# A change to a kernel

A Trainium2 kernel in raw Bass. Each change is traced through the code before it is run; then its result is given, and at the end why.

## The kernel

This version passes the check below. Parts that the changes do not touch are left out, as marked.

~~~python
# ... lines 1 to 10 stand in the diff
P = 128
B, T, D = 32, 256, 128
PAIRS = B // 2
TOK = 2 * T
TILES = TOK // P
EPS = 1e-5
H, G, HD = 16, 4, 8
QB = 8
NB = T // QB
KROWS = G * HD
# ... lines 21 to 25 left out
GROUPS = 4
# ... lines 27 to 29 left out
ALL_GROUPS = GROUPS * PAIRS
# ... lines 31 to 34 left out
NE, NG, TOPK, TOPG, ROUTE_SCALE = 16, 4, 4, 2, 2.5
# ... lines 36 to 40 left out
SG = 2
BATCHES = 32
HB = 6
# ... lines 44 to 52 stand in the diff
    ("wo_x", (P, G * D)), ("e_near", (SQ * HD, SUBS * T)), ("e_far", (SQ * HD, SUBS * T)), ("wg_t", (P, NE)), ("w1_t", (P, NE * P)),
    ("w3_t", (P, NE * P)), ("w2_t", (P, NE * P)), ("b1_r", (1, NE * P)), ("b3_c", (P, NE)), ("b2_r", (WROWS, D)),
    ("one_of", (BPARTS, BPARTS)), ("c_t", (P, 2 * B)), ("wmod", (P, 2 * 6 * D)), ("win_t", (P, 2 * DI)),
# ... lines 56 to 58 left out
    ("ident", (P, P)), ("mask_d", (P, G * QB)), ("sel_r", (P, P)), ("tie", (P, NG * NG)), ("sel_d", (P, 2 * 32)),
]
def build(nc, dram, out, q_rows, w_rows_d, dt_rows, bc_rows):
    ctx = ExitStack()
    with ctx:
        def sb(name, shape, dt=F32):
            return ctx.enter_context(nc.sbuf_tensor(name, shape, dt))
        def sem(name):
            return ctx.enter_context(nc.semaphore(name))
        bank = [ctx.enter_context(nc.psum_tensor(f"bank{k}", [P, 512], F32)) for k in range(8)]
# ... lines 69 to 92 left out
        tie = sb("tie", [P, NG * NG])
        mod = sb("mod", [P, 12, B])
        zero64 = sb("zero64", [P, NE])
# ... lines 96 to 135 left out
        work = sb("work", [P, HB * TOK + RING * 2 * TOK])
        def cut(lo, n):
            return work[:, lo:lo + n]
# ... lines 139 to 142 left out
        hb = [cut(k * TOK, TOK) for k in range(HB)]
        ring = [cut((HB + 2 * k) * TOK, 2 * TOK).rearrange("p (r t) -> p r t", r=2) for k in range(RING)]
        conv_s, conv_t = step[:, 0, :], step[:, 2, :]
# ... lines 146 to 166 stand in the diff
        a_h, b_h, n_h, f_h = sem("a_h"), sem("b_h"), sem("n_h"), sem("f_h")
        LN_A = ln_buffers("a", xn_a, a_h)
        LN_B = ln_buffers("b", xn_b, b_h)
# ... lines 170 to 201 left out
        a_s, a_max, a_exp, a_t, a_tc, a_pv, a_ao, a_inv, a_dg, a_r, a_on = (
            sem("a_" + n) for n in ("s", "max", "exp", "t", "tc", "pv", "ao", "inv", "dg", "r", "on"))
        a_wo, a_y, a_back, a_res = (sem("a_" + n) for n in ("wo", "y", "back", "res"))
        m_logit, m_exp, m_ch, m_wt, m_cp, m_out = (sem("m_" + n) for n in ("logit", "exp", "ch", "wt", "cp", "out"))
        m_in = [sem(f"m_in{k}") for k in range(WB)]
        m_g, m_t, m_a, m_u, m_b, m_p, m_w2 = (sem("m_" + n) for n in ("g", "t", "a", "u", "b", "p", "w2"))
# ... lines 208 to 214 left out
        s_in = [sem(f"s_in{k}") for k in range(RING)]
        s_da, s_dbx, s_h, s_hc, s_y, s_g, s_yv = (sem("s_" + n) for n in ("da", "dbx", "h", "hc", "y", "g", "yv"))
# ... lines 217 to 223 left out
        def tile(ap, t):
            return ap[:, t * P:(t + 1) * P]
        def tokens(ap):
# ... lines 227 to 261 stand in the diff
        LAST_AT = {
            1: dict(
                m_store_sync=187, s_rows_sync=345, s_rows_in_sync=[348, 352, 351, 354],
                s_store_sync=[340, 345], f_store_sync=527, a_back_tensor=150, m_weights_tensor=186,
                m_back_tensor=276, s_turned_tensor=293, s_in_x_tensor=[298, 317],
                s_step_tensor=[330, 331], s_rows_tensor=335, s_in_z_tensor=[398, 412],
                f_out_tensor=494, f_back_tensor=507, f_turned_tensor=519, f_mix_tensor=523,
                f_end_tensor=528, b_norm_scalar=157, b_turned_scalar=159, m_weights_scalar=188,
# ... lines 270 to 277 stand in the diff
                f_root_gpsimd=500,
            ),
            2: dict(
                s_rows_sync=354, s_rows_in_sync=[361, 365, 365, 368], s_store_sync=[347, 354],
                a_back_tensor=150, b_turned_tensor=159, m_weights_tensor=177, m_back_tensor=309,
                s_turned_tensor=311, s_in_x_tensor=[328, 334], s_step_tensor=[344, 345],
                s_rows_tensor=349, s_in_z_tensor=[393, 395], f_out_tensor=504, f_back_tensor=505,
                f_turned_tensor=519, f_mix_tensor=520, f_end_tensor=528, b_turned_scalar=159,
                m_weights_scalar=179, m_end_scalar=299, s_norm_scalar=313, s_turned_scalar=319,
                s_conv_scalar=[331, 339], s_step_scalar=[346, 347], s_rows_scalar=353,
                s_z_scalar=[393, 396], f_out_scalar=508, f_turned_scalar=521, f_norm_scalar=519,
                f_mix_scalar=525, a_end_vector=151, m_end_vector=305, s_stats_vector=306,
                s_conv_vector=[[329, 329, 330, 330], [335, 336, 338, 340]], s_silu_vector=[332,
                340], s_step_vector=[345, 355], s_zgate_vector=[390, 398], s_end_vector=[442, 498],
                f_res_vector=508, f_stats_vector=508, f_end_vector=526, s_root_gpsimd=307,
# ... lines 293 to 301 stand in the diff
            ),
        }
# ... lines 304 to 307 left out
        FREE_LAG = dict(
            m_gate_tensor=1, m_up_tensor=2, m_down_tensor=8, m_tanh_scalar=2, m_up_vector=3,
            m_silu_vector=2, m_weigh_gpsimd=4, m_fetch_sync=-3,
        )
        LATE_SCAN = {1: (364, 24), 2: (375, 27), 3: (388, 27)}
        LATE_LAG = dict(
# ... lines 314 to 338 left out
        def ups_before(st):
            lag = EXPERT + AT["m_up_tensor"]
            return max(0, min(FREE, (st - 1 - lag) // EVERY + 1))
# ... lines 342 to 354 left out
        def gap(at):
            return -((EXPERT + AT["m_gate_tensor"] - 1 - at) // EVERY)
        GAP = dict(back=gap(AT["m_back_tensor"]), turned=gap(AT["s_turned_tensor"]), x=[gap(at) for at in AT["s_in_x_tensor"]],
                   step=gap(AT["s_step_tensor"][1]), rows=gap(AT["s_rows_tensor"]), out=gap(AT["f_out_tensor"]),
                   z=[gap(at) for at in AT["s_in_z_tensor"]])
# ... lines 360 to 363 left out
        def batch_due(name, st):
            p, rest = divmod(st - SCAN - AT[name], STEPS)
            if rest in BATCH_AT and 0 <= p < PAIRS - len(LAST_AT):
                return p, BATCH_AT.index(rest)
            return next(((p, at.index(st - LATE_LAG[name])) for p, at in LATE_AT.items() if st - LATE_LAG[name] in at), None)
        def groups_valued(st):
            return max(0, min(ALL_GROUPS, (st - 1 - AT["a_values_tensor"]) // GROUP_STEPS + 1))
        def ln_stats_vector(dve, L, x, p):
            if p:
                dve.wait_ge(L["s_xn"], p)
            for t in range(TILES):
                last = nc.vector.bn_stats(L["st"][:, t, :], x[:, t, :])
            last.then_inc(L["s_st"], 1)
            dve.wait_ge(L["s_st"], p + 1)
            for t in range(TILES):
# ... lines 379 to 406 stand in the diff
                last = nc.scalar.activation(L["xn"][:, t, :], x[:, t, :], ACT.Identity, bias=L["nw"][:, t:t + 1],
                                            scale=L["rstd"][:, t:t + 1])
            last.then_inc(L["s_xn"], 1)
        def ln_tensor(pe, L, dst, p):
            pe.wait_ge(L["s_xn"], p + 1)
            for t in range(TILES):
                last = nc.tensor.transpose(tile(dst, t), L["xn"][:, t, :], ident[:, :])
            last.then_inc(L["s_tr"], 1)
        def ln_out_scalar(act, L, p, shift, scale, src, h):
            act.wait_ge(L["s_tr"], p + 1)
# ... lines 417 to 419 left out
            last.then_inc(L["s_h"], 1)
# ... lines 421 to 428 left out
        def a_turned_tensor(pe, p, st):
            if groups_valued(st):
                pe.wait_ge(a_on, groups_valued(st))
# ... lines 432 to 473 left out
        def a_store_sync(sp, p):
# ... lines 475 to 480 left out
        def a_scatter_sync(sp, p, b, k, j):
# ... lines 482 to 486 left out
            for r in range(2):
                t0 = b * T + r * (T // 2) + SQ * Q_SUBS * k
                rows = q_rows[t0:t0 + SQ * Q_SUBS, :]
                lo = 64 * r + KROWS + HD * j
                sp.dma_start(q_all[lo:lo + HD, subs, H * j:H * (j + 1)],
                             rows.rearrange("(x a) (d h) -> a d x h", a=SQ, h=H)[j]).then_inc(qa_in[Q_PIECES * b + k], 16)
                own = q_all[64 * r + HD * j:64 * r + HD * (j + 1), subs, :].rearrange("p x (a h) -> p (x a) h", h=H)
                heads = slice(j * (H // G), (j + 1) * (H // G))
                sp.dma_start(own[:, :, heads],
                             rows.rearrange("t (d h) -> d t h", h=H)[:, :, heads]).then_inc(qg_in[Q_PIECES * b + k], 16)
        def a_spread_sync(sp, p, b, q):
# ... lines 498 to 501 left out
            for r in range(2):
                sp.dma_start(ke_k[r][:, q * KE_SUBS:(q + 1) * KE_SUBS, :],
                             half(k_t[p % 2], b).unsqueeze(1).broadcast_to([KROWS, KE_SUBS, T])).then_inc(ke_in[q], 16)
# ... lines 505 to 519 stand in the diff
                        x = x0 + 2 * k + h
                        last = nc.tensor.matmul(bank[r][64 * h:64 * h + 64, k * T:(k + 1) * T], q_all[64 * r:64 * r + QROWS, x, :],
                                                ke_q[r][:, x, :], start=True, stop=True)
                    if k:
                        last.then_inc(a_s, 1)
        def a_max_vector(dve, n):
            c = n % CHUNKS
            dve.wait_ge(a_s, n + 1)
            nc.vector.tensor_reduce(nmax[:, 2 * c:2 * c + 2], bank[n % 2][:, :].rearrange("p (k t) -> p k t", k=2),
                                    AX_X, ALU.max, negate=True).then_inc(a_max, 1)
        def a_exp_scalar(act, n):
            c = n % CHUNKS
            act.wait_ge(a_max, n + 1)
            if n >= 2:
                act.wait_ge(a_t, n - 1)
            for k in range(2):
                i = 2 * c + k
                last = nc.scalar.activation(probs[:, n % 2, k, :], bank[n % 2][:, k * T:(k + 1) * T], ACT.Exp,
# ... lines 538 to 554 stand in the diff
            p, g = divmod(n, GROUPS)
            pe.wait_ge(a_tc, CPG * (n + 1))
            if n:
                pe.wait_ge(a_on, n)
# ... lines 559 to 577 left out
        def a_values_scalar(act, n):
            act.wait_ge(a_pv, n + 1)
            if n:
                act.wait_ge(a_on, n)
            nc.scalar.activation(ao_raw[:, :], bank[3][:, :], ACT.Copy).then_inc(a_ao, 1)
        def a_inverse_vector(dve, n):
            cols = slice(BPG * (n % GROUPS), BPG * (n % GROUPS + 1))
            dve.wait_ge(a_exp, CPG * (n + 1))
            nc.vector.reciprocal(rinv[:, cols], rsum[:, cols]).then_inc(a_inv, 1)
            dve.wait_ge(a_inv, n + 1)
            if n:
                dve.wait_ge(a_r, n)
# ... lines 590 to 597 stand in the diff
            dve.wait_ge(a_r, n + 1)
            if n >= 2 and n % 2 == 0:
                dve.wait_ge(a_wo, n // 2)
            cols = slice(BPG * QB * (n % 2), BPG * QB * (n % 2 + 1))
            by_query = "p (t g) -> p t g"
            nc.vector.tensor_tensor(ao[:, :, cols].rearrange("p g t -> p t g"), ao_raw[:, :].rearrange(by_query, g=G),
                                    bank[3][:, :].rearrange(by_query, g=G), ALU.mult).then_inc(a_on, 1)
        def a_out_tensor(pe, p, b):
            pe.wait_ge(a_on, GROUPS * p + 2 * (b + 1))
# ... lines 607 to 617 left out
        def a_back_tensor(pe, p):
# ... lines 619 to 623 left out
        def a_end_vector(dve, p):
# ... lines 625 to 628 left out
            nc.vector.tensor_tensor(x1[:, p % 2, :, :], x_in[:, :, :], tokens(bank[3]), ALU.add).then_inc(a_res, 1)
        def b_stats_vector(dve, p):
            dve.wait_ge(a_res, p + 1)
            ln_stats_vector(dve, LN_B, x1[:, p % 2, :, :], p)
        def b_turned_tensor(pe, p):
            pe.wait_ge(a_res, p + 1)
            ln_tensor(pe, LN_B, bank[3], p)
        def b_norm_scalar(act, p):
            act.wait_ge(a_back, p + 1)
            ln_norm_scalar(act, LN_B, x1[:, p % 2, :, :], p)
        def b_turned_scalar(act, p):
# ... lines 640 to 642 left out
        def m_logits_tensor(pe, p):
# ... lines 644 to 647 left out
        def m_logits_scalar(act, p):
            act.wait_ge(m_logit, p + 1)
            if p:
                act.wait_ge(m_ch, ROUTE_STEPS * p)
            nc.scalar.activation(gate[:, :, :].rearrange("p t e -> p (t e)"), bank[3][:, 0:TILES * NE], ACT.Exp,
                                 scale=-1.0).then_inc(m_exp, 1)
        def m_route_vector(dve, p, k):
            if k == 0:
                dve.wait_ge(m_exp, p + 1)
                if p:
                    dve.wait_ge(m_wt, p)
# ... lines 659 to 688 stand in the diff
            elif k == 9:
                nc.vector.scalar_tensor_tensor(masked[:, :, :].rearrange(flat_e, g=NG), open_, -1.0,
                                               masked[:, :, :].rearrange(flat_e, g=NG), ALU.add, ALU.add).then_inc(m_ch, 1)
            elif k == 10:
                for t in range(TILES):
                    last = nc.vector.max(top8[:, t, :], masked[:, t, :])
# ... lines 695 to 722 stand in the diff
                pe.wait_ge(a_on, groups_valued(st))
            for t in range(TILES):
                last = nc.tensor.transpose(tile(bank[3], t)[0:WROWS, :], we[:, t, :], ident[:, :])
            last.then_inc(m_wt, 1)
        def m_weights_scalar(act, p):
# ... lines 728 to 732 left out
        def m_store_sync(sp, p):
# ... lines 734 to 738 left out
        def m_fetch_sync(sp, p, e):
# ... lines 740 to 744 left out
            sp.dma_start(w_bc[:, n % WB, :], w_rows_d[e:e + 1, :].broadcast_to([P, TOK])).then_inc(m_in[n % WB], 16)
# ... lines 746 to 756 left out
        def m_gate_tensor(pe, p, e):
# ... lines 758 to 760 left out
            if n >= FREE:
                pe.wait_ge(a_exp, ALL_CHUNKS)
                pe.wait_ge(m_b, FREE)
                pe.wait_ge(m_a, n)
            else:
                m_gate_waits_tensor(pe, n)
# ... lines 767 to 772 stand in the diff
                pe.wait_ge(n_h, (n - GAP["turned"]) // NE + 1)
            for h in range(NH):
                if n >= GAP["x"][h] and (n - GAP["x"][h]) % NE == 0:
# ... lines 776 to 780 left out
            if n >= GAP["out"] and (n - GAP["out"]) % NE == 0:
                pe.wait_ge(f_y, (n - GAP["out"]) // NE + 1)
# ... lines 783 to 790 stand in the diff
            if n:
                act.wait_ge(m_a, n)
            nc.scalar.activation(th[:, :], gate_bank(n)[:, :], ACT.Tanh, scale=0.5).then_inc(m_t, 1)
        def m_silu_vector(dve, p, e):
# ... lines 795 to 798 left out
            nc.vector.scalar_tensor_tensor(zh[:, n % 3, :], th[:, :], 1.0, gate_bank(n)[:, :], ALU.add, ALU.mult).then_inc(m_a, 1)
        def m_up_tensor(pe, p, e, st):
            n = NE * p + e
            if n < FREE:
                pe.wait_ge(a_exp, min(st // 8, ALL_CHUNKS // 2 - 1) * 2 + 1)
            else:
                pe.wait_ge(a_exp, ALL_CHUNKS)
            if n:
                pe.wait_ge(m_b, n)
            nc.tensor.matmul(up_bank(n)[:, :], w3_t[:, e, :], h_b[:, p % 2, :], start=True, stop=True).then_inc(m_u, 1)
        def m_up_vector(dve, p, e):
            n = NE * p + e
            dve.wait_ge(m_u, n + 1)
            dve.wait_ge(m_a, n + 1)
            nc.vector.scalar_tensor_tensor(zh[:, n % 3, :], up_bank(n)[:, :], b3_c[:, e:e + 1], zh[:, n % 3, :],
                                           ALU.add, ALU.mult).then_inc(m_b, 1)
        def m_weigh_gpsimd(pool, p, e):
            n = NE * p + e
            pool.wait_ge(m_b, n + 1)
            pool.wait_ge(m_in[n % WB], 16 * (n // WB + 1))
            nc.gpsimd.tensor_tensor(zh[:, n % 3, :], zh[:, n % 3, :], w_bc[:, n % WB, :], ALU.mult).then_inc(m_p, 1)
# ... lines 820 to 823 left out
        def m_end_scalar(act, p):
# ... lines 825 to 829 left out
        def m_back_tensor(pe, p):
            pe.wait_ge(b_y, p + 1)
            pe.wait_ge(m_a, experts_by(GAP["back"], p))
# ... lines 833 to 835 left out
        def m_end_vector(dve, p):
# ... lines 837 to 839 left out
            nc.vector.tensor_tensor(x_b[:, p % 2, :, :], x1[:, p % 2, :, :], tokens(bank[4]), ALU.add).then_inc(b_x, 1)
        def s_stats_vector(dve, p):
            dve.wait_ge(b_x, p + 1)
            ln_stats_vector(dve, LN_S, x_b[:, p % 2, :, :], p)
        def s_norm_scalar(act, p):
# ... lines 845 to 848 left out
        def s_turned_tensor(pe, p):
            pe.wait_ge(b_x, p + 1)
            pe.wait_ge(m_a, experts_by(GAP["turned"], p))
# ... lines 852 to 856 left out
        def s_in_x_tensor(pe, p, h):
            pe.wait_ge(n_h, p + 1)
            pe.wait_ge(m_a, experts_by(GAP["x"][h], p))
# ... lines 860 to 862 left out
        def s_in_z_tensor(pe, p, h):
            pe.wait_ge(m_a, experts_by(GAP["z"][h], p))
# ... lines 865 to 871 left out
        def s_conv_vector(dve, p, h, back):
            a, x = (ap.rearrange("p (b t) -> p b t", b=2) for ap in (conv_s, bank[4][:, :]))
            if back == 0:
# ... lines 875 to 879 left out
                nc.vector.tensor_scalar(a, x, conv_w[:, h, KC - 1:KC], conv_b[:, h:h + 1], ALU.mult, ALU.add).then_inc(s_cv, 1)
            else:
                dve.wait_ge(s_cv, KC * (2 * p + h) + back)
                nc.vector.scalar_tensor_tensor(a[:, :, back:], x[:, :, 0:T - back], conv_w[:, h, KC - 1 - back:KC - back],
                                               a[:, :, back:], ALU.mult, ALU.add).then_inc(s_cv, 1)
# ... lines 885 to 891 left out
        def s_silu_vector(dve, p, h):
# ... lines 893 to 898 left out
            nc.vector.scalar_tensor_tensor(x_conv(p, h), conv_t, 1.0, conv_s, ALU.add, ALU.mult).then_inc(s_xc, 1)
        def s_step_tensor(pe, p, h):
            pe.wait_ge(s_xc, NH * (p + 1))
            pe.wait_ge(m_a, experts_by(GAP["step"], p))
# ... lines 903 to 913 left out
        def s_step_vector(dve, p, h):
# ... lines 915 to 919 left out
            nc.vector.tensor_tensor(dt_x[h], dt_s[h], x_conv(p, h), ALU.mult).then_inc(s_dtx_p, 1)
        def s_rows_tensor(pe, p):
            pe.wait_ge(s_dt, NH * (p + 1))
            pe.wait_ge(m_a, experts_by(GAP["rows"], p))
# ... lines 924 to 935 left out
        def s_zgate_vector(dve, p, h):
# ... lines 937 to 939 left out
            nc.vector.scalar_tensor_tensor(z_gate[:, h, :], gz_t[h], 1.0, bank[4][:, :], ALU.add, ALU.mult).then_inc(s_zg, 1)
# ... lines 941 to 944 left out
        def s_zero_last_vector(dve):
            dve.wait_ge(m_b, NE * PAIRS)
            nc.vector.memset(segments(bank[1][:, :])[:, :, 0:1], 0.0).then_inc(s_z1, 1)
        def s_rows_sync(sp, p):
# ... lines 949 to 953 left out
        def s_store_sync(sp, p, h):
            sp.wait_ge(s_dtx_p, 2 * p + h + 1)
            if p:
                for k in range(RING):
                    sp.wait_ge(s_in[k], 16 * FETCHES // RING * (p - 1) + 16 * FETCHES // RING // 2 * (h + 1))
# ... lines 959 to 964 left out
        def s_rows_in_sync(sp, p, k):
# ... lines 966 to 973 left out
            sp.dma_start(bc[:, k, :], bc_rows[8 * k:8 * k + 8, :].unsqueeze(0).broadcast_to([DC, P // DC, TOK])).then_inc(bc_in[k], 16)
# ... lines 975 to 988 left out
        def s_fetch_sync(sp, p, n):
# ... lines 990 to 996 left out
            sp.dma_start(ring[n % RING].rearrange("p r t -> p (r t)"),
                         dt_rows[DC * j:DC * (j + 1), :].unsqueeze(1).broadcast_to([DC, P // DC, 2 * TOK])).then_inc(s_in[n % RING], 16)
        def landed(p, n):
            return 16 * (FETCHES // RING * p + n // RING + 1)
# ... lines 1001 to 1003 left out
        def s_rows_copy_scalar(act, p, s):
# ... lines 1005 to 1007 left out
            elif s == 0:
                act.wait_ge(a_tc, ALL_CHUNKS)
            else:
                act.wait_ge(m_a, NE * PAIRS)
            nc.scalar.activation(c_bank[s][:, :], bc[:, SG + s, :], ACT.Copy).then_inc(s_c, 1)
        def s_decay_scalar(act, p, m):
            n, j, s = batch(m)
# ... lines 1015 to 1036 stand in the diff
            dve.wait_ge(s_dbx, at + 1)
            dve.wait_ge(s_da, at + 1)
            nc.vector.tensor_tensor_scan(hb[at % HB], decay_bank(p, m)[:, :], hb[at % HB], 0.0, ALU.mult, ALU.add).then_inc(s_h, 1)
        def s_read_gpsimd(pool, p, m):
            at = BATCHES * p + m
            pool.wait_ge(s_h, at + 1)
            if m in (0, 4):
                pool.wait_ge(bc_in[SG + batch(m)[2]], 16 * (p + 1))
            nc.gpsimd.tensor_tensor(hb[at % HB], hb[at % HB], bc[:, SG + batch(m)[2], :], ALU.mult).then_inc(s_hc, 1)
        def s_read_vector(dve, p, m):
            s = batch(m)[2]
            at = BATCHES * p + m
            dve.wait_ge(s_h, at + 1)
            if m in (0, 4, 8):
                dve.wait_ge(s_c, copies(p, m))
            nc.vector.tensor_tensor(hb[at % HB], hb[at % HB], c_bank[s][:, :], ALU.mult).then_inc(s_hd, 1)
        def s_sum_tensor(pe, p, m):
# ... lines 1054 to 1066 left out
            last.then_inc(s_y, 1)
        def s_end_vector(dve, p, h):
            dve.wait_ge(s_zg, 2 * p + h + 1)
            dve.wait_ge(s_y, BATCHES // 4 * p + BATCHES // 8 * (h + 1))
            nc.vector.scalar_tensor_tensor(z_gate[:, h, :], z_gate[:, h, :], 0.5, bank[7][:, :], ALU.mult, ALU.mult).then_inc(s_g, 1)
            dve.wait_ge(s_g, 2 * p + h + 1)
            nc.vector.scalar_tensor_tensor(z_gate[:, h, :], x_conv(p, h), d_par[:, h:h + 1], z_gate[:, h, :],
                                           ALU.mult, ALU.add).then_inc(s_yv, 1)
        def f_out_tensor(pe, p):
            pe.wait_ge(s_yv, NH * (p + 1))
            pe.wait_ge(m_a, experts_by(GAP["out"], p))
# ... lines 1078 to 1090 left out
        def f_back_tensor(pe, p, st):
            pe.wait_ge(f_y, p + 1)
            if groups_valued(st):
                pe.wait_ge(a_on, groups_valued(st))
            back_tensor(y_x, bank[3], f_bk)
        def f_res_vector(dve, p):
            dve.wait_ge(f_bk, 2 * p + 1)
            nc.vector.tensor_tensor(x_b[:, p % 2, :, :], x_b[:, p % 2, :, :], tokens(bank[3]), ALU.add).then_inc(f_x3, 1)
        def f_stats_vector(dve, p):
# ... lines 1100 to 1104 left out
        def f_turned_tensor(pe, p):
            pe.wait_ge(f_x3, p + 1)
            pe.wait_ge(a_on, groups_valued(place("f_turned_tensor", p)))
# ... lines 1108 to 1127 left out
        def f_end_vector(dve, p):
            dve.wait_ge(f_bk, 2 * p + 2)
            nc.vector.tensor_tensor(x_b[:, p % 2, :, :], x_b[:, p % 2, :, :], tokens(bank[3]), ALU.add).then_inc(f_x, 1)
        def f_store_sync(sp, p):
            sp.wait_ge(f_x, p + 1)
            sp.dma_start(out[p].rearrange("(t q) d -> q t d", q=P), x_b[:, p % 2, :, :]).then_inc(o_out[p % 2], 16)
        def step_sync(sp, st):
# ... lines 1135 to 1142 left out
            if p is not None:
                if p:
                    sp.wait_ge(a_res, p)
                sp.wait_ge(a_xn, before("x_a_sync", st))
# ... lines 1147 to 1227 left out
            p = due("a_back_tensor", st)
            if p is not None:
                a_back_tensor(pe, p)
            p = due("b_turned_tensor", st)
            if p is not None:
                b_turned_tensor(pe, p)
            p = due("m_logits_tensor", st)
            if p is not None:
                m_logits_tensor(pe, p)
            p = due("m_weights_tensor", st)
            if p is not None:
                m_weights_tensor(pe, p, st)
            p = due("m_back_tensor", st)
# ... lines 1241 to 1359 left out
        def step_vector(dve, st):
# ... lines 1361 to 1379 left out
            n = group_due(AT["a_scale_vector"], st)
            if n is not None:
                a_scale_vector(dve, n)
            p = due("a_stats_vector", st)
# ... lines 1384 to 1386 left out
            p = due("a_end_vector", st)
            if p is not None:
                a_end_vector(dve, p)
            p = due("b_stats_vector", st)
            if p is not None:
                b_stats_vector(dve, p)
            for k in range(ROUTE_STEPS):
                p = due("m_route_vector", st, k)
                if p is not None:
                    m_route_vector(dve, p, k)
            p = due("m_end_vector", st)
            if p is not None:
                m_end_vector(dve, p)
            p = due("s_stats_vector", st)
            if p is not None:
                s_stats_vector(dve, p)
# ... lines 1403 to 1454 left out
        def b1_parts_vector(dve, k):
# ... lines 1456 to 1471 left out
            elif k < 8:
                dve.wait_ge(b1_step, 5)
                part = (b1_p, b1_m, b1_l)[k - 5]
                nc.vector.tensor_scalar(part, part, one_of[:, k - 5:k - 4], None, ALU.mult).then_inc(b1_step, 1)
            elif k == 8:
                dve.wait_ge(b1_step, 8)
                nc.vector.tensor_tensor(b1_p, b1_p, b1_m, ALU.add).then_inc(b1_step, 1)
            else:
                dve.wait_ge(b1_step, 9)
                nc.vector.tensor_tensor(b1_p, b1_p, b1_l, ALU.add).then_inc(b1_done, 1)
# ... lines 1482 to 1499 left out
        def setup_vector(dve):
# ... lines 1501 to 1503 left out
            nc.vector.tensor_scalar(b2_r, b2_r, 2.0, None, ALU.mult).then_inc(b2_done, 1)
            dve.wait_ge(s_nega, 1)
            nc.vector.tensor_scalar(neg_a[:, :], neg_a[:, :], -1.0, None, ALU.mult).then_inc(s_setv, 1)
        B1_AT = [24 + 8 * k for k in range(10)]
        SETUP, LATE = AT["a_query_tensor"] + 2, AT["m_logits_tensor"] - 1
        with nc.Block() as block:
# ... lines 1510 to 1538 left out
            def _(dve):
# ... lines 1540 to 1544 left out
                for m in range(12):
# ... lines 1546 to 1550 left out
                    else:
                        nc.vector.tensor_scalar(sgn, src, 0.0, 2.0, ALU.is_ge, ALU.mult).then_inc(s_modv, 1)
# ... lines 1553 to 1617 left out
def kernel(**inputs):
# ... lines 1619 to 1622 left out
    one = np.float32
# ... lines 1624 to 1643 left out
    tie = np.tile((j[None, :] < j[:, None]).astype(one).reshape(1, -1), (P, 1))
# ... lines 1645 to 1662 left out
    for name, shape in IN_SHAPES:
# ... lines 1664 to 1674 left out
~~~

## The check

Each version is built for the chip and then run in the instruction-level simulator with its race detector on. The run must end, and the outputs must be finite and agree with the reference within bounds. A version can fail by a data race, a semaphore race, a deadlock, NaN or inf, wrong values, a read of memory that it has not written, or a refusal by the build. The simulator fills memory that was never written with NaN and refuses most reads of bytes that still belong to an earlier tile.

## Change 1, to the kernel above

~~~diff
--- before.py
+++ after.py
@@ -1,10 +1,10 @@
 import itertools
+import math
 from contextlib import ExitStack
 import concourse.bass as bass
 from concourse import mybir
 F32 = mybir.dt.float32
 BF16 = mybir.dt.bfloat16
-I32 = mybir.dt.int32
 ALU = mybir.AluOpType
 ACT = mybir.ActivationFunctionType
 AX_X = mybir.AxisListType.X
@@ -44,9 +44,6 @@
 XSLOTS = 3
 RING = 4
 FETCHES = DI // DC
-ROOT_SEED = 0x5F3759DF
-ROOT_STEPS = 3
-ROOT_MARKS = 3 + 4 * ROOT_STEPS
 SA, CA, GA, SB, CB, GB = range(6)
 IN_SHAPES = [
     ("x", (PAIRS, TOK, D)), ("wq_t", (P, P)), ("wk_t", (P, KROWS)), ("wv_t", (P, KROWS)),
@@ -146,21 +143,28 @@
         dt_s = [step[:, 0, :], step[:, 2, :]]
         dt_x = [step[:, 1, :], step[:, 0, :]]
         gz_t = [step[:, 2, :], step[:, 1, :]]
+        def route(lo, *shape):
+            ap = bank[3][:, lo:lo + math.prod(shape)]
+            if len(shape) == 1:
+                return ap
+            if len(shape) == 2:
+                return ap.rearrange("p (a b) -> p a b", b=shape[1])
+            return ap.rearrange("p (a b c) -> p a b c", b=shape[1], c=shape[2])
         gate = sb("gate", [P, TILES, NE])
         score = sb("score", [P, TILES, NE])
         masked = sb("masked", [P, TILES, NE])
         picked = sb("picked", [P, TILES, NE])
-        equal = sb("equal", [P, TILES, NE])
         prefix = sb("prefix", [P, TILES, NE])
-        top8 = sb("top8", [P, TILES, 8])
-        few = sb("few", [P, TILES])
         gmax = sb("gmax", [P, TILES, NG])
         beats = sb("beats", [P, TILES, NG, NG])
-        ties = sb("ties", [P, TILES, NG, NG])
-        grank = sb("grank", [P, TILES, NG])
+        gate_p, ties_p, equal_p, picked_p = (route(64 * k, TILES, NE) for k in range(4))
+        ties = route(64, TILES, NG, NG)
+        gmax_p, open_p = (route(256 + 16 * k, TILES, NG) for k in range(2))
+        top8 = route(288, TILES, 8)
+        few = route(320, TILES)
         we = sb("we", [P, TILES, WROWS])
         def ln_buffers(name, xn, s_done):
-            return dict(st=sb("st_" + name, [P, TILES, 6]), mv=sb("mv_" + name, [P, TILES, 2]), sd=sb("sd_" + name, [P, TILES]),
+            return dict(st=sb("st_" + name, [P, TILES, 6]), mv=sb("mv_" + name, [P, TILES, 2]),
                         rstd=sb("rstd_" + name, [P, TILES]), nw=sb("nw_" + name, [P, TILES]), xn=xn,
                         s_st=sem(name + "_st"), s_mv=sem(name + "_mv"), s_nw=sem(name + "_nw"), s_rstd=sem(name + "_rstd"),
                         s_xn=sem(name + "_xn"), s_tr=sem(name + "_tr"), s_h=s_done)
@@ -227,35 +231,34 @@
             return ap.rearrange("p (t d) -> p t d", t=TILES)
         STEPS = 4 * CHUNKS
         LAST_PAIR, FREE_PAIR = PAIRS - 1, PAIRS - 2
-        ROUTE_STEPS, EXPERT, EVERY = 21, 192, 8
+        ROUTE_STEPS, EXPERT, EVERY = 20, 192, 8
         SCAN = 388
         GROUP_STEPS = 4 * CPG
         FIRST, LAST = -101, STEPS * (PAIRS - 1) + 535
         AT = dict(
             a_out_tensor=[77, 144], a_out_scalar=[77, 146], s_end_vector=[449, 503],
             a_spread_sync=[[-24, -26, -7, 5], [19, 35, 48, 69]], a_scatter_sync=[[-18, 10], [40,
-            68]], x_a_sync=-108, x_res_sync=104, a_store_sync=-33, m_store_sync=179,
-            m_fetch_sync=-8, s_rows_sync=376, s_rows_in_sync=[378, 391, 386, 380],
+            68]], x_a_sync=-108, x_res_sync=104, a_store_sync=-33, m_store_sync=183,
+            m_fetch_sync=-9, s_rows_sync=376, s_rows_in_sync=[378, 391, 386, 380],
             s_store_sync=[372, 374], s_fetch_sync=-12, f_store_sync=539, m_gate_tensor=1,
             m_up_tensor=5, m_down_tensor=11, a_turn_tensor=[6, 9], a_values_tensor=39,
             a_inverse_tensor=41, s_sum_tensor=6, a_turned_tensor=-47, a_keys_tensor=-40,
             a_values_in_tensor=-35, a_query_tensor=-32, f_end_tensor=530, a_back_tensor=148,
-            b_turned_tensor=157, m_logits_tensor=165, m_weights_tensor=178, m_back_tensor=326,
+            b_turned_tensor=157, m_logits_tensor=165, m_weights_tensor=181, m_back_tensor=326,
             s_turned_tensor=341, s_in_x_tensor=[347, 357], s_step_tensor=[367, 367],
             s_rows_tensor=372, s_in_z_tensor=[391, 396], f_out_tensor=507, f_back_tensor=510,
             f_turned_tensor=524, f_mix_tensor=527, s_decay_scalar=-1, m_tanh_scalar=3,
             a_turn_scalar=[9, 12], a_exp_scalar=[3, 5], a_values_scalar=42, a_norm_scalar=-51,
             a_turned_scalar=-42, a_keys_scalar=-39, a_values_in_scalar=-34, a_query_scalar=-29,
-            b_norm_scalar=158, b_turned_scalar=161, m_logits_scalar=167, m_weights_scalar=179,
+            b_norm_scalar=158, b_turned_scalar=161, m_logits_scalar=167, m_weights_scalar=182,
             m_end_scalar=324, s_norm_scalar=337, s_turned_scalar=344, s_conv_scalar=[351, 361],
             s_step_scalar=[367, 370], s_rows_scalar=373, s_z_scalar=[392, 399], f_out_scalar=510,
             f_turned_scalar=525, f_norm_scalar=524, f_mix_scalar=527, s_scan_vector=1,
             a_max_vector=[2, 3], m_up_vector=6, m_silu_vector=3, a_inverse_vector=34,
-            a_scale_vector=45, a_stats_vector=-89, a_end_vector=149, b_stats_vector=152,
-            m_route_vector=[167, 167, 167, 167, 169, 169, 169, 169, 170, 170, 170, 171, 172, 172,
-            173, 173, 174, 174, 174, 178, 178], m_end_vector=327, s_stats_vector=328,
+            a_scale_vector=45, a_stats_vector=-82, a_end_vector=149, b_stats_vector=152,
+            m_route_vector=[174, 174, 174, 175, 175, 175, 175, 176, 176, 176, 177, 177, 177, 177, 178, 178, 178, 178, 179, 179], m_end_vector=327, s_stats_vector=328,
             s_conv_vector=[[348, 352, 352, 352], [359, 360, 360, 360]], s_silu_vector=[357, 364],
-            s_zgate_vector=[392, 399], f_res_vector=512, f_stats_vector=519, f_end_vector=532,
+            s_zgate_vector=[392, 399], f_res_vector=512, f_stats_vector=512, f_end_vector=532,
             s_read_gpsimd=4, m_weigh_gpsimd=8, s_input_gpsimd=-3, a_root_gpsimd=-81,
             b_root_gpsimd=154, s_root_gpsimd=328, f_root_gpsimd=521, s_step_vector=[368, 372],
         )
@@ -270,8 +273,7 @@
                 m_end_scalar=282, s_norm_scalar=294, s_turned_scalar=294, s_conv_scalar=[315, 329],
                 s_step_scalar=[334, 334], s_rows_scalar=342, s_z_scalar=[401, 417],
                 f_out_scalar=498, f_turned_scalar=528, f_norm_scalar=523, f_mix_scalar=528,
-                a_end_vector=152, m_route_vector=[166, 168, 169, 170, 170, 170, 175, 175, 177, 177,
-                178, 179, 179, 180, 181, 182, 184, 184, 185, 186, 186], m_end_vector=281,
+                a_end_vector=152, m_route_vector=[166, 168, 169, 170, 170, 170, 175, 175, 177, 177, 178, 179, 179, 180, 181, 182, 184, 184, 185, 186], m_end_vector=281,
                 s_stats_vector=283, s_conv_vector=[[303, 308, 308, 310], [323, 324, 325, 325]],
                 s_silu_vector=[314, 325], s_step_vector=[333, 340], s_zgate_vector=[405, 419],
                 s_end_vector=[418, 480], f_res_vector=506, f_stats_vector=512, s_root_gpsimd=285,
@@ -293,9 +295,9 @@
                 f_root_gpsimd=515,
             ),
             3: dict(
-                f_store_sync=534, a_back_tensor=149, b_turned_tensor=157, m_weights_tensor=178,
+                f_store_sync=534, a_back_tensor=149, b_turned_tensor=157, m_weights_tensor=181,
                 s_rows_tensor=373, f_out_tensor=504, f_turned_tensor=523, f_end_tensor=530,
-                b_turned_scalar=165, m_weights_scalar=180, m_end_scalar=323, s_norm_scalar=331,
+                b_turned_scalar=165, m_weights_scalar=182, m_end_scalar=323, s_norm_scalar=331,
                 f_out_scalar=511, f_turned_scalar=523, f_norm_scalar=521, a_end_vector=151,
                 s_silu_vector=[352, 360], s_step_vector=[364, 367], s_end_vector=[449, 500],
                 f_stats_vector=514,
@@ -379,28 +381,13 @@
                 last = nc.vector.bn_aggr(L["mv"][:, t, :], L["st"][:, t, :])
             last.then_inc(L["s_mv"], 1)
         def ln_root_gpsimd(pool, L, p):
-            v, y, t, n = L["sd"][:, :], L["rstd"][:, :], L["nw"][:, :], ROOT_MARKS * p
             pool.wait_ge(L["s_mv"], p + 1)
             if p:
                 pool.wait_ge(L["s_xn"], p)
-            nc.gpsimd.tensor_scalar(v, L["mv"][:, :, 1], EPS, None, ALU.add).then_inc(L["s_nw"], 1)
-            pool.wait_ge(L["s_nw"], n + 1)
-            nc.gpsimd.tensor_scalar(y.bitcast(I32), v.bitcast(I32), -0.5, float(ROOT_SEED), ALU.mult, ALU.add).then_inc(L["s_nw"], 1)
-            n += 2
-            for k in range(ROOT_STEPS):
-                pool.wait_ge(L["s_nw"], n)
-                nc.gpsimd.tensor_tensor(t, v, y, ALU.mult).then_inc(L["s_nw"], 1)
-                pool.wait_ge(L["s_nw"], n + 1)
-                nc.gpsimd.tensor_tensor(t, t, y, ALU.mult).then_inc(L["s_nw"], 1)
-                pool.wait_ge(L["s_nw"], n + 2)
-                nc.gpsimd.tensor_scalar(t, t, -0.5, 1.5, ALU.mult, ALU.add).then_inc(L["s_nw"], 1)
-                pool.wait_ge(L["s_nw"], n + 3)
-                nc.gpsimd.tensor_tensor(y, y, t, ALU.mult).then_inc(L["s_nw"], 1)
-                n += 4
-            pool.wait_ge(L["s_nw"], n)
-            nc.gpsimd.tensor_tensor(t, y, L["mv"][:, :, 0], ALU.mult).then_inc(L["s_nw"], 1)
-            pool.wait_ge(L["s_nw"], n + 1)
-            nc.gpsimd.tensor_scalar(t, t, -1.0, None, ALU.mult).then_inc(L["s_rstd"], 1)
+            nc.gpsimd.tensor_scalar(L["rstd"][:, :], L["mv"][:, :, 1], EPS, -0.5, ALU.add, ALU.pow).then_inc(L["s_nw"], 1)
+            pool.wait_ge(L["s_nw"], p + 1)
+            nc.gpsimd.scalar_tensor_tensor(L["nw"][:, :], L["mv"][:, :, 0], -1.0, L["rstd"][:, :], ALU.mult,
+                                           ALU.mult).then_inc(L["s_rstd"], 1)
         def ln_norm_scalar(act, L, x, p):
             act.wait_ge(L["s_rstd"], p + 1)
             for t in range(TILES):
@@ -505,15 +492,15 @@
         def a_scores_tensor(pe, n, st):
             p, c = divmod(n, CHUNKS)
             b, x0 = c // (CHUNKS // 2), 2 * (c % (CHUNKS // 2))
+            if ups_before(st):
+                pe.wait_ge(m_b, ups_before(st))
+            if n:
+                pe.wait_ge(a_exp, n)
             if x0 % Q_SUBS == 0:
                 pe.wait_ge(qa_in[Q_PIECES * b + x0 // Q_SUBS], 16 * QB * (p + 1))
                 pe.wait_ge(qg_in[Q_PIECES * b + x0 // Q_SUBS], 16 * QB * (p + 1))
             if x0 % KE_SUBS == 0:
                 pe.wait_ge(ke_in[x0 // KE_SUBS], 32 * (2 * p + b + 1))
-            if n:
-                pe.wait_ge(a_exp, n)
-            if ups_before(st):
-                pe.wait_ge(m_b, ups_before(st))
             for k in range(2):
                 for r in range(2):
                     for h in range(2):
@@ -538,17 +525,17 @@
                                             bias=nmax[:, i:i + 1], accum_out=rsum[:, i:i + 1])
             last.then_inc(a_exp, 1)
         def a_turn_tensor(pe, n):
-            pe.wait_ge(a_exp, n + 1)
             if n:
                 pe.wait_ge(a_tc, n)
+            pe.wait_ge(a_exp, n + 1)
             for kh in range(2):
                 for k in range(2):
                     last = nc.tensor.transpose(tile(bank[2], 2 * kh + k), probs[:, n % 2, k, kh * P:(kh + 1) * P], ident[:, :])
             last.then_inc(a_t, 1)
         def a_turn_scalar(act, n):
-            act.wait_ge(a_t, n + 1)
             if n % CPG == 0 and n:
                 act.wait_ge(a_pv, n // CPG)
+            act.wait_ge(a_t, n + 1)
             by_head = probs_t[:, n % CPG, :, :, :].rearrange("p k i (r c) -> p (k i) r c", r=H // G)
             nc.scalar.activation(by_head, bank[2][:, :].rearrange("p (x c r) -> p x r c", x=4, r=H // G), ACT.Copy).then_inc(a_tc, 1)
         def a_values_tensor(pe, n):
@@ -590,8 +577,8 @@
             nc.vector.tensor_tensor(dg[:, :, :], rinv[:, cols].unsqueeze(2).broadcast_to([P, BPG, G * QB]),
                                     mask_d[:, :].unsqueeze(1).broadcast_to([P, BPG, G * QB]), ALU.mult).then_inc(a_dg, 1)
         def a_inverse_tensor(pe, n):
+            pe.wait_ge(a_ao, n + 1)
             pe.wait_ge(a_dg, n + 1)
-            pe.wait_ge(a_ao, n + 1)
             nc.tensor.matmul(bank[3][:, :], sel_r[:, :], dg[:, :, :].rearrange("p i c -> p (i c)"), start=True,
                              stop=True).then_inc(a_r, 1)
         def a_scale_vector(dve, n):
@@ -659,30 +646,32 @@
             if ROUTE_STEPS * p + k:
                 dve.wait_ge(m_ch, ROUTE_STEPS * p + k)
             by_group = [P, TILES, NG, NG]
-            other, own = gmax[:, :, :].unsqueeze(2).broadcast_to(by_group), gmax[:, :, :].unsqueeze(3).broadcast_to(by_group)
+            other, own = gmax[:, :, :].unsqueeze(2).broadcast_to(by_group), gmax_p.unsqueeze(3).broadcast_to(by_group)
             flat_g, flat_e = "p t j i -> p t (j i)", "p t (g k) -> p (t g) k"
-            open_ = grank[:, :, :].rearrange("p t g -> p (t g)").unsqueeze(2).broadcast_to([P, TILES * NG, NE // NG])
+            open_ = open_p.rearrange("p t g -> p (t g)").unsqueeze(2).broadcast_to([P, TILES * NG, NE // NG])
             fourth = top8[:, :, TOPK - 1:TOPK].broadcast_to([P, TILES, NE])
-            few_e = few[:, :].unsqueeze(2).broadcast_to([P, TILES, NE])
+            few_e = few.unsqueeze(2).broadcast_to([P, TILES, NE])
             if k == 0:
-                nc.vector.tensor_scalar(gate[:, :, :], gate[:, :, :], 1.0, None, ALU.add).then_inc(m_ch, 1)
+                nc.vector.tensor_scalar(gate_p, gate[:, :, :], 1.0, None, ALU.add).then_inc(m_ch, 1)
             elif k == 1:
-                nc.vector.reciprocal(score[:, :, :], gate[:, :, :]).then_inc(m_ch, 1)
+                nc.vector.reciprocal(score[:, :, :], gate_p).then_inc(m_ch, 1)
             elif k == 2:
-                nc.vector.tensor_reduce(gmax[:, :, :], score[:, :, :].rearrange("p t (g k) -> p t g k", g=NG), AX_X,
-                                        ALU.max).then_inc(m_ch, 1)
+                by_member = score[:, :, :].rearrange("p t (g k) -> p t g k", g=NG)
+                nc.vector.tensor_reduce(gmax[:, :, :], by_member, AX_X, ALU.max)
+                nc.vector.tensor_reduce(gmax_p, by_member, AX_X, ALU.max).then_inc(m_ch, 1)
             elif k == 3:
                 nc.vector.tensor_tensor(beats[:, :, :, :], other, own, ALU.is_gt)
-                nc.vector.tensor_tensor(ties[:, :, :, :], other, own, ALU.is_equal).then_inc(m_ch, 1)
+                nc.vector.tensor_tensor(ties, other, own, ALU.is_equal).then_inc(m_ch, 1)
             elif k == 4:
-                nc.vector.tensor_tensor(ties[:, :, :, :].rearrange(flat_g), ties[:, :, :, :].rearrange(flat_g),
-                                        tie[:, :].unsqueeze(1).broadcast_to([P, TILES, NG * NG]), ALU.mult).then_inc(m_ch, 1)
+                nc.vector.tensor_tensor(ties_p, ties_p, tie[:, :].unsqueeze(1).broadcast_to([P, TILES, NG * NG]),
+                                        ALU.mult).then_inc(m_ch, 1)
             elif k == 5:
-                nc.vector.tensor_tensor(beats[:, :, :, :], beats[:, :, :, :], ties[:, :, :, :], ALU.add).then_inc(m_ch, 1)
+                nc.vector.tensor_tensor(beats[:, :, :, :].rearrange(flat_g), beats[:, :, :, :].rearrange(flat_g), ties_p,
+                                        ALU.add).then_inc(m_ch, 1)
             elif k == 6:
-                nc.vector.tensor_reduce(grank[:, :, :], beats[:, :, :, :], AX_X, ALU.add).then_inc(m_ch, 1)
+                nc.vector.tensor_reduce(open_p, beats[:, :, :, :], AX_X, ALU.add).then_inc(m_ch, 1)
             elif k == 7:
-                nc.vector.tensor_scalar(grank[:, :, :], grank[:, :, :], TOPG - 0.5, None, ALU.is_lt).then_inc(m_ch, 1)
+                nc.vector.tensor_scalar(open_p, open_p, TOPG - 0.5, None, ALU.is_lt).then_inc(m_ch, 1)
             elif k == 8:
                 nc.vector.tensor_tensor(masked[:, :, :].rearrange(flat_e, g=NG), score[:, :, :].rearrange(flat_e, g=NG), open_,
                                         ALU.mult).then_inc(m_ch, 1)
@@ -695,28 +684,27 @@
                 last.then_inc(m_ch, 1)
             elif k == 11:
                 nc.vector.tensor_tensor(picked[:, :, :], masked[:, :, :], fourth, ALU.is_gt)
-                nc.vector.tensor_tensor(equal[:, :, :], masked[:, :, :], fourth, ALU.is_equal).then_inc(m_ch, 1)
+                nc.vector.tensor_tensor(equal_p, masked[:, :, :], fourth, ALU.is_equal).then_inc(m_ch, 1)
             elif k == 12:
                 for t in range(TILES):
-                    nc.vector.tensor_tensor_scan(prefix[:, t, :], equal[:, t, :], zero64[:, :], 0.0, ALU.add, ALU.add)
-                nc.vector.tensor_reduce(few[:, :], picked[:, :, :], AX_X, ALU.add).then_inc(m_ch, 1)
+                    nc.vector.tensor_tensor_scan(prefix[:, t, :], equal_p[:, t, :], zero64[:, :], 0.0, ALU.add, ALU.add)
+                nc.vector.tensor_reduce(few, picked[:, :, :], AX_X, ALU.add).then_inc(m_ch, 1)
             elif k == 13:
                 nc.vector.tensor_tensor(prefix[:, :, :], prefix[:, :, :], few_e, ALU.add).then_inc(m_ch, 1)
             elif k == 14:
-                nc.vector.scalar_tensor_tensor(equal[:, :, :], prefix[:, :, :], TOPK + 0.5, equal[:, :, :], ALU.is_lt,
+                nc.vector.scalar_tensor_tensor(equal_p, prefix[:, :, :], TOPK + 0.5, equal_p, ALU.is_lt,
                                                ALU.mult).then_inc(m_ch, 1)
             elif k == 15:
-                nc.vector.tensor_tensor(picked[:, :, :], picked[:, :, :], equal[:, :, :], ALU.add).then_inc(m_ch, 1)
+                nc.vector.tensor_tensor(picked_p, picked[:, :, :], equal_p, ALU.add).then_inc(m_ch, 1)
             elif k == 16:
-                nc.vector.tensor_tensor(picked[:, :, :], picked[:, :, :], score[:, :, :], ALU.mult).then_inc(m_ch, 1)
+                nc.vector.tensor_tensor(picked[:, :, :], picked_p, score[:, :, :], ALU.mult).then_inc(m_ch, 1)
             elif k == 17:
-                nc.vector.tensor_reduce(few[:, :], picked[:, :, :], AX_X, ALU.add).then_inc(m_ch, 1)
+                nc.vector.tensor_reduce(few, picked[:, :, :], AX_X, ALU.add).then_inc(m_ch, 1)
             elif k == 18:
-                nc.vector.reciprocal(few[:, :], few[:, :]).then_inc(m_ch, 1)
-            elif k == 19:
-                nc.vector.tensor_scalar(few[:, :], few[:, :], 0.5 * ROUTE_SCALE, None, ALU.mult).then_inc(m_ch, 1)
+                nc.vector.reciprocal(few, few).then_inc(m_ch, 1)
             else:
-                nc.vector.tensor_tensor(we[:, :, 0:NE], picked[:, :, :], few_e, ALU.mult).then_inc(m_ch, 1)
+                nc.vector.scalar_tensor_tensor(we[:, :, 0:NE], picked[:, :, :], 0.5 * ROUTE_SCALE, few_e, ALU.mult,
+                                               ALU.mult).then_inc(m_ch, 1)
         def m_weights_tensor(pe, p, st):
             pe.wait_ge(m_ch, ROUTE_STEPS * (p + 1))
             if groups_valued(st):
@@ -767,6 +755,8 @@
             nc.tensor.matmul(gate_bank(n)[:, :], b1_w[:, e * P:(e + 1) * P], ones[:, :], start=True, stop=False)
             nc.tensor.matmul(gate_bank(n)[:, :], w1_t[:, e, :], h_b[:, p % 2, :], start=False, stop=True).then_inc(m_g, 1)
         def m_gate_waits_tensor(pe, n):
+            if n:
+                pe.wait_ge(m_a, n)
             if n >= GAP["back"] and (n - GAP["back"]) % NE == 0:
                 pe.wait_ge(b_x, (n - GAP["back"]) // NE + 1)
             if n >= GAP["turned"] and (n - GAP["turned"]) % NE == 0:
@@ -783,8 +773,6 @@
             for h in range(NH):
                 if n >= GAP["z"][h] and (n - GAP["z"][h]) % NE == 0:
                     pe.wait_ge(s_zg, 2 * ((n - GAP["z"][h]) // NE) + h + 1)
-            if n:
-                pe.wait_ge(m_a, n)
         def m_tanh_scalar(act, p, e):
             n = NE * p + e
             act.wait_ge(m_g, n + 1)
@@ -1015,22 +1003,22 @@
             at = BATCHES * p + m
             if at == 0:
                 act.wait_ge(s_z0, 1)
-            act.wait_ge(s_in[n % RING], landed(p, n))
             if p >= FREE_PAIR and (p, m) != (FREE_PAIR, 0):
+                act.wait_ge(s_h, at - 1)
                 act.wait_ge(s_z1, 1)
-                act.wait_ge(s_h, at - 1)
             elif at:
                 act.wait_ge(s_h, at)
+            act.wait_ge(s_in[n % RING], landed(p, n))
             nc.scalar.activation(segments(decay_bank(p, m)[:, :])[:, :, 1:], segments(ring[n % RING][:, 0, :])[:, :, 1:], ACT.Exp,
                                  scale=neg_a[:, SG * j + s:SG * j + s + 1]).then_inc(s_da, 1)
         def s_input_gpsimd(pool, p, m):
             n, j, s = batch(m)
             at = BATCHES * p + m
+            if at >= HB:
+                pool.wait_ge(s_y, (at - HB) // 4 + 1)
+            pool.wait_ge(s_in[n % RING], landed(p, n))
             if m in (0, 4):
                 pool.wait_ge(bc_in[s], 16 * (p + 1))
-            pool.wait_ge(s_in[n % RING], landed(p, n))
-            if at >= HB:
-                pool.wait_ge(s_y, (at - HB) // 4 + 1)
             nc.gpsimd.tensor_tensor(hb[at % HB], ring[n % RING][:, 1, :], bc[:, s, :], ALU.mult).then_inc(s_dbx, 1)
         def s_scan_vector(dve, p, m):
             at = BATCHES * p + m
~~~

### Trace

1. The diff, in order.
- `math` is imported; `I32` and the ROOT constants go.
- `route(lo, ...)` makes views of `bank[3]`. `gate_p, ties_p, equal_p, picked_p`, `ties`, `gmax_p`, `open_p`, `top8` and `few` are placed there. SBUF `equal`, `top8`, `few`, `ties`, `grank` and `sd` go.
- `ROUTE_STEPS` goes from 21 to 20. Default times change: route 174..179, weights 181/182, store 183, fetch lag -9, `a_stats` -82, `f_stats` 512. LAST_AT 1 and 3 change.
- `ln_root_gpsimd` becomes a `pow` and a `scalar_tensor_tensor`.
- Waits are reordered in scores, turn, inverse, gate, decay and input.
- Route bodies use the PSUM views; old steps 19 and 20 merge.

2. Do the views overlap? TILES = 4 and NE = 16, so each [4,16] view is 64 columns: `gate_p` 0..63, `ties_p` 64..127, `equal_p` 128..191, `picked_p` 192..255. `ties` [4,4,4] is also 64..127, the same data as `ties_p` on purpose. `gmax_p` is 256..271, `open_p` 272..287, `top8` 288..319, `few` 320..323. All lie inside 512 fp32 columns and all are fp32, so the 4-byte write rule holds.

3. Does an instruction take two PSUM tensor inputs? The Trainium skill (PSUM page) says VectorE reads the second as zeros. k=3: `gmax` SBUF, `gmax_p` PSUM. k=4: `ties_p` and SBUF `tie`. k=5: `beats` and `ties_p`. k=8: `score` and `open_`. k=9: `open_` and `masked`. k=11: `masked` and `fourth`. k=12: `equal_p` and `zero64`. k=13: `prefix` and `few_e`. k=14: `prefix` and `equal_p`. k=15: `picked` and `equal_p`. k=16: `picked_p` and `score`. k=19: `picked` and `few_e`. One each.

4. Is each view written before it is read? `gate_p` k=0 then k=1; `gmax_p` k=2 then k=3; `ties` k=3 then k=4; `open_p` k=6, 7, then 8; `top8` k=10 then 11; `equal_p` k=11 then 12, rewritten at 14; `few` k=12 then 13, rewritten at 17; `picked_p` k=15 then 16. Each step waits on `m_ch` at `ROUTE_STEPS * p + k`. Steps k=2, 3, 10, 11 and 12 mark only their last instruction; the earlier ones precede it on the in-order Vector queue. Semaphore totals: k=0..19 gives 20 increments, equal to ROUTE_STEPS. The default list has 20 entries and the LAST_AT 1 list has 20.

5. Value of the merge: 1/sum, then `picked * 1.25 * few`, equals the old two-step product. k=5 flattens `beats` to [P,4,16], matching `ties_p`. Values hold.

6. Who else touches bank 3 during the route? EXPERT 192, EVERY 8 and NE 16 give 128 steps per pair, hence 32-step groups. The next pair's group 0 has values at 39+128 = 167, inverse at 169, scale at 173; group 1 values fall at 199. Route k=0 at 174 follows `a_scale_vector` on the same engine, which waited `a_r`, and that chain covers `a_pv` and `a_ao`. The logits read by ScalarE is covered by `m_exp`. The next TensorE write to the bank is `m_weights_tensor` at 181, behind `m_ch` of 20(p+1). None lies inside 174..179.

7. The last pair keeps route times 166..186 in bank 3. It has no following attention; its own last group is 135..141. Pair 12's f phase ends near 148 in this frame and pair 13's begins near 248. `m_weights_tensor=186` waits for `m_ch`. No collision there.

8. Pair 14: LAST_AT 2 keeps `m_weights_tensor=177` with the default route ending at 179. Can TensorE block at 177 something that Vector needs first? Vector step 179 includes `m_silu_vector` of expert 222 (192+1776+3 = 1971 = 1792+179), which needs the gate at TensorE step 177. The order inside `step_tensor` is left out where the gate is issued. Of the printed calls, `m_weights_tensor` comes after `a_back`, `b_turned` and logits, and the AT dict lists gate, up and down before these. Nothing printed puts the gate after the weights. `a_max_vector` at 178 and 179 uses scores whose single call increments `a_s` twice, paired on 8-step boundaries (176). No cycle can be shown.

9. Store and fetch: the store is at 183 and the first fetch at 192-9 = 183, the same sync step. A fetch issued first while it waits for the store would hang. Their order in `step_sync` is in left-out lines; AT names store before fetch. Nothing printed shows the bad order. For the last pair, with the FREE lag, the fetch is at 188 after the store at 187.

10. Statistics: `f_stats_vector=512` now equals `f_res_vector=512`. A stats call placed before the residual would hang, but LAST_AT 2 has both at 508 in passing code, where the same order is exercised. `a_stats_vector` -82 still precedes `a_root_gpsimd` -81 and lies after FIRST = -101.

11. Root on GpSimd: `(var + EPS) pow -0.5` into `rstd`, then `mean * -1 * rstd` into `nw`. `s_nw` counts one per pair and the wait is `p + 1`. Operands are all SBUF fp32, and each Q7 core reads its own partitions. The first write waits for `s_xn` of p, covering the earlier readers. The input is positive, so it is finite. The Trainium skill does not say whether `pow` or this two-op form is accepted on this engine; a refusal is possible but unsupported.

12. Reordered waits: every moved `wait_ge` stands before the same instruction with the same value, so the set of conditions is equal. In `m_gate_waits_tensor`, `m_a` moves ahead of others that remain. A single queue needs all of them either way. No change in reachability.

13. Could k=0 writing `gate_p` race the scale's read of bank 3? Both are on VectorE, which is strict FIFO, and the Vector page states the next operation does not start until the pipe empties. The later read is not of fresh data, so the stale-read warning does not apply.

14. Weighing: the riskiest new access is the route's use of bank 3 between two attention groups. It is closed by the scale's `dve.wait_ge(a_r, n + 1)` before it and `pe.wait_ge(m_ch, ROUTE_STEPS * (p + 1))` after it. Residual doubt rests on the GpSimd operations and on the same-step orders in steps 8 and 9. The forecast is a pass.

Verdict before the run: it passes the check (chance of passing: 70 in 100).

### Result

The version was refused by the build.

~~~text
AssertionError: tensor_scalar on nc.gpsimd: op0=add and op1=pow must each be one of bypass, add, subtract, mult, max, min, is_equal, is_gt, is_ge, is_le, is_lt, the Pool engine's TENSOR_SCALAR op set (neuron-cc: NCC_IXCG966 "Instruction engine check failed (Pool)"; a bit-vector op pair is a Vector-engine-only form there, NCC_IBIR766). not_equal and the bit-vector ops run on nc.vector.tensor_scalar; divide, pow, mod and abs_max on neither engine's tensor_scalar
  line 1660, in kernel: build(nc, dram, out, q_rows, w_rows_d, dt_rows, bc_rows)
  line 1505, in build: @block.gpsimd
  line 1511, in _: ln_root_gpsimd(pool, LN_A, 0)
  line 387, in ln_root_gpsimd: nc.gpsimd.tensor_scalar(L["rstd"][:, :], L["mv"][:, :, 1], EPS, -0.5, ALU.add, ALU.pow).then_inc(L["s_nw"], 1)
~~~

## Trying a fix

The build refuses `tensor_scalar` on `nc.gpsimd` because its pair is op0=add, op1=pow, and Pool's set has no pow. The change brought that pair into `ln_root_gpsimd`; step 11 named the risk and then forecast past it. The message excludes pow from both engines' `tensor_scalar`, so moving the line to Vector would not help. A repair can supply 1/sqrt(var + EPS) from Pool's operations. The seeded Newton steps that passed do so: per pair 2 + 4 * 3 + 1 = 15 marks on `s_nw`, with `sd` holding var + EPS throughout. The same helper serves every LN call. Its closing `scalar_tensor_tensor` is also new on Pool and has no passing use there in the printed code, so the earlier two-instruction form replaces it too.

~~~diff
--- before.py
+++ after.py
@@ -6,4 +6,5 @@
 F32 = mybir.dt.float32
 BF16 = mybir.dt.bfloat16
+I32 = mybir.dt.int32
 ALU = mybir.AluOpType
 ACT = mybir.ActivationFunctionType
@@ -45,4 +46,7 @@
 RING = 4
 FETCHES = DI // DC
+ROOT_SEED = 0x5F3759DF
+ROOT_STEPS = 3
+ROOT_MARKS = 3 + 4 * ROOT_STEPS
 SA, CA, GA, SB, CB, GB = range(6)
 IN_SHAPES = [
@@ -165,5 +169,5 @@
         we = sb("we", [P, TILES, WROWS])
         def ln_buffers(name, xn, s_done):
-            return dict(st=sb("st_" + name, [P, TILES, 6]), mv=sb("mv_" + name, [P, TILES, 2]),
+            return dict(st=sb("st_" + name, [P, TILES, 6]), mv=sb("mv_" + name, [P, TILES, 2]), sd=sb("sd_" + name, [P, TILES]),
                         rstd=sb("rstd_" + name, [P, TILES]), nw=sb("nw_" + name, [P, TILES]), xn=xn,
                         s_st=sem(name + "_st"), s_mv=sem(name + "_mv"), s_nw=sem(name + "_nw"), s_rstd=sem(name + "_rstd"),
@@ -385,8 +389,23 @@
             if p:
                 pool.wait_ge(L["s_xn"], p)
-            nc.gpsimd.tensor_scalar(L["rstd"][:, :], L["mv"][:, :, 1], EPS, -0.5, ALU.add, ALU.pow).then_inc(L["s_nw"], 1)
-            pool.wait_ge(L["s_nw"], p + 1)
-            nc.gpsimd.scalar_tensor_tensor(L["nw"][:, :], L["mv"][:, :, 0], -1.0, L["rstd"][:, :], ALU.mult,
-                                           ALU.mult).then_inc(L["s_rstd"], 1)
+            v, y, t, n = L["sd"][:, :], L["rstd"][:, :], L["nw"][:, :], ROOT_MARKS * p
+            nc.gpsimd.tensor_scalar(v, L["mv"][:, :, 1], EPS, None, ALU.add).then_inc(L["s_nw"], 1)
+            pool.wait_ge(L["s_nw"], n + 1)
+            nc.gpsimd.tensor_scalar(y.bitcast(I32), v.bitcast(I32), -0.5, float(ROOT_SEED), ALU.mult, ALU.add).then_inc(L["s_nw"], 1)
+            n += 2
+            for k in range(ROOT_STEPS):
+                pool.wait_ge(L["s_nw"], n)
+                nc.gpsimd.tensor_tensor(t, v, y, ALU.mult).then_inc(L["s_nw"], 1)
+                pool.wait_ge(L["s_nw"], n + 1)
+                nc.gpsimd.tensor_tensor(t, t, y, ALU.mult).then_inc(L["s_nw"], 1)
+                pool.wait_ge(L["s_nw"], n + 2)
+                nc.gpsimd.tensor_scalar(t, t, -0.5, 1.5, ALU.mult, ALU.add).then_inc(L["s_nw"], 1)
+                pool.wait_ge(L["s_nw"], n + 3)
+                nc.gpsimd.tensor_tensor(y, y, t, ALU.mult).then_inc(L["s_nw"], 1)
+                n += 4
+            pool.wait_ge(L["s_nw"], n)
+            nc.gpsimd.tensor_tensor(t, y, L["mv"][:, :, 0], ALU.mult).then_inc(L["s_nw"], 1)
+            pool.wait_ge(L["s_nw"], n + 1)
+            nc.gpsimd.tensor_scalar(t, t, -1.0, None, ALU.mult).then_inc(L["s_rstd"], 1)
         def ln_norm_scalar(act, L, x, p):
             act.wait_ge(L["s_rstd"], p + 1)
~~~

Every Pool operation in the helper is again one that passed, and its waits count 15 marks per pair as before. The `sd` buffers return, but the routing tables stay in `bank[3]`, so SBUF still shrinks overall. The main risk is a fault hidden by the refusal: a cycle around pair 14, where weights stay at 177 and 179 while routing now ends at 179, or the store and fetch both at 183. A pass is more likely than not. Chance of passing: 77 in 100.

The patched version failed with a data race.

~~~text
RaceCondition: Single-core race (core 0)
WRITE(bank3) without proper synchronization with prior op READ(bank3) which is DVE instruction #2709, but this WRITE is only synchronized with DVE instructions through #2707.
Prior Instruction I-34904 : DVE TensorTensor wait:S[a_wo]>=30 out=[dt.float32@ao_set:[[1024, 128], [1, 128], [256, 4]]] in=[dt.float32@ao_raw_set:[[512, 128], [1, 512]], dt.float32@bank3_set:[[512, 128], [1, 512]]] op=AluOpType.mult  update:S[a_on]++1
Current Instruction I-34911 : DVE TensorScalarPtr wait:S[m_ch]>=280 out=[dt.float32@bank3_set:[[512, 128], [1, 64]]] in=[dt.float32@gate_set:[[64, 128], [1, 64]], 1] op0=AluOpType.add reverse0=False op1=AluOpType.bypass reverse1=False apply_transpose=False is_tensor_scalar_addr=False is_scalar_tensor_tensor=False is_tensor_tensor_scan=False negate_second_output=False  update:S[m_ch]++1
~~~

### A second try, on top of the first

The first cause holds and its patch worked: the build now passes, and a race it hid shows. In the prior instruction `a_wo` >= 30 is n // 2, so it is `a_scale_vector` of group 60, reading `bank[3]` at Vector step 45 + 32 * 60 = 1965. In the current one `m_ch` >= 280 is 20 * 14, so it is route k=0 of pair 14, at 174 + 128 * 14 = 1966, writing `gate_p` in that bank. The change moved `gate_p` there. k=0 waits for `m_exp`, `m_wt` and `m_ch`; none follows that read, and step 13's queue order does not count. A repair can wait for the scale's own mark: `a_on` at 4p + 5, capped at 64 for pair 15. Later route steps follow through `m_ch`, so k=0 is the one place.

~~~diff
--- before.py
+++ after.py
@@ -661,4 +661,5 @@
             if k == 0:
                 dve.wait_ge(m_exp, p + 1)
+                dve.wait_ge(a_on, min(GROUPS * (p + 1) + 1, ALL_GROUPS))
                 if p:
                     dve.wait_ge(m_wt, p)
~~~

For pair 14 the wait is 61, the mark of group 60, so the write follows the reported read. The new risk is waiting for a mark Vector has yet to issue. By default group 4p + 4 is scaled at 173 and routing starts at 174; for pair 15 all 64 groups precede step 166, so no such wait arises. What remains is another hidden fault, such as a cycle at pair 14's weights or a further unordered access to the bank. Chance of passing: 79 in 100.

The patched version passed the check.

The run confirms that the build accepts the Newton chain and that waiting on `a_on` orders pair 14's first route write after the scale's read; it was not run on a chip. The patch cures both faults for the check. It gives up the two-instruction root and the removal of `sd`. No run tested `scalar_tensor_tensor` on `nc.gpsimd` alone, so replacing it is not proven necessary. The pair 14 cycle feared in both forecasts did not appear.

## Why change 1 failed

Two rules decide the case. The first stands in the build's message: both ops of a Pool `tensor_scalar` must be in that engine's set. The passing kernel kept to add and mult in `ln_root_gpsimd`, which protected it. The restored chain has 16 instructions, 15 of them on `s_nw`, matching `ROOT_MARKS = 3 + 4 * ROOT_STEPS`.

The second rule is the race detector's: a VectorE instruction's write must follow an earlier VectorE instruction's read of the same bytes through a semaphore wait or an explicit drain, even though both are on one engine. In `a_scale_vector` the wait on `a_r` stands before the read of `bank[3]`, so it orders the read after TensorE's write and orders nothing after the read. A wait on that instruction's own `a_on` mark does, and so would a wait on the mark of a later instruction that is ordered after it. Before the change route step k=0 wrote `gate` in SBUF and had no bytes in common with the scale.

On a chip. The build refuses this version, so no program exists and nothing reaches a chip.

The trace in hindsight. Step 11 reached the right line and called a refusal "possible but unsupported", then step 14 forecast a pass. The printed diff held a warning: the passing kernel spent 16 dependent Pool instructions on an inverse root and the `nw` term (14 and 2), and its `tensor_scalar` calls there used only `ALU.add` and `ALU.mult`. No printed line of that kernel uses `ALU.pow` on any engine. That is a strong sign, not proof.

Step 13 asked the right question and closed it wrongly. It relied on the queue and on the sentence that the next operation does not start until the pipe empties, but the Trainium skill's VectorE page adds that a next op which is not held starts earlier. The detector reported that very pair. Step 14 then named the scale's wait on `a_r` as the closing edge, although it precedes the read in question.

The patched version passed with the orders that steps 8 and 9 left in doubt unchanged, so neither was a deadlock. The operand, column and increment counts of steps 2 to 4 recount correctly.

To carry over. When a change gives a Pool `tensor_scalar` an ALU op that the kernel never used there, check both ops against that engine's op set before tracing any schedule. When scratch moves into a shared PSUM bank, find for each first write a wait on the mark of the last reader, or on a mark ordered after that reader, or an explicit drain behind it, on the same engine too; a wait placed before that read does not order the write.
